# A change to a kernel

A Trainium2 kernel in raw Bass. Each change is traced through the code before it is run; then its result is given, and at the end why.

## The inputs

From the reference program:

~~~python
kernel_name = 'mk_flamingo_gated_d2_seqx_r8_11a623'
~~~

The reference program's inputs, by name, type and shape:

~~~text
x: float32 [16, 128, 128]
ctx_1024: float32 [16, 128, 128]
g_xattn: float32 [2]
g_ffn: float32 [2]
L0_xattn_Wq: float32 [128, 128]
L0_xattn_bq: float32 [128]
L0_xattn_Wk: float32 [128, 128]
L0_xattn_bk: float32 [128]
L0_xattn_Wv: float32 [128, 128]
L0_xattn_bv: float32 [128]
L0_xattn_Wo: float32 [128, 128]
L0_xattn_bo: float32 [128]
L0_ffn_router_w: float32 [128, 8]
L0_ffn_router_b: float32 [8]
L0_ffn_w1: float32 [8, 128, 1024]
L0_ffn_w2: float32 [8, 512, 128]
L1_xattn_w_q: float32 [128, 128]
L1_xattn_w_k: float32 [128, 128]
L1_xattn_w_v: float32 [128, 128]
L1_xattn_w_o: float32 [128, 128]
L1_ffn_W1: float32 [8, 128, 512]
L1_ffn_b1: float32 [8, 512]
L1_ffn_W2: float32 [8, 512, 128]
L1_ffn_b2: float32 [8, 128]
~~~

## The kernel

This version passes the check below. Parts that the changes do not touch are left out, as marked.

~~~python
import numpy as np
import concourse.bass as bass
from concourse import mybir
from contextlib import ExitStack
class Chain:
    def __init__(self, eng, sem):
        self.eng, self.sem, self.base, self.k, self.inside = eng, sem, 0, 0, None
    def link(self, ins):
        ins.then_inc(self.sem, 1)
        self.k += 1
        self.eng.wait_ge(self.sem, self.base + self.k)
    def enter(self, i, per):
        self.inside = (self.base + self.k, per)
        self.base, self.k = self.base + self.k + i * per, 0
    def leave(self, turns):
        start, per = self.inside
        assert self.k == per, (self.k, per)
        self.base, self.k, self.inside = start + per * turns, 0, None
# ... lines 19 to 39 left out
def build(nc, A, out):
# ... lines 41 to 43 left out
    NB, T, D = A["x"].shape
    H, HD = 16, 8
# ... lines 46 to 49 left out
    G, GB = 4, NB // 4
    GT = GB * T
    NTOK = NB * T
# ... lines 53 to 55 left out
    R = 4
    RW = 2 * R
    EPS = 1e-5
    NEWTON = 3
    ROUND = 1.5 * 2.0 ** 23
    PARTS = 3
    SK = PARTS * PARTS * HD
# ... lines 63 to 69 stand in the diff
    def sem(name):
        return ctx.enter_context(nc.semaphore(name))
    def bc(ap, at, n):
        shape = list(ap.shape)
        return ap.unsqueeze(at).broadcast_to(shape[:at] + [n] + shape[at:])
    def scratch(name, shape, dt=f32):
        return nc.dram_tensor(name, shape, dt, kind="Internal").ap()
    with ctx:
        band_d = scratch("band_d", (NB, 2 * T))
        kstack_d = scratch("kstack_d", (PARTS, PARTS, HD * H, NTOK), bf16)
        qparts_d = scratch("qparts_d", (PARTS, HD * H, NTOK), bf16)
        rows_d = {k: scratch(f"rows_{k}_d", (NTOK, D)) for k in "bd"}
        back_d = {k: scratch(f"back_{k}_d", (NTOK + K * T, D)) for k in "bd"}
        b2pair_d = scratch("b2pair_d", (NE, D))
        bank = [ctx.enter_context(nc.psum_tensor(f"bank{i}", [128, 512], f32)) for i in range(4)]
        pairA = ctx.enter_context(nc.psum_tensor("pairA", [128, 2, 512], f32))
        pairB = ctx.enter_context(nc.psum_tensor("pairB", [128, 2, 512], f32))
        bank += [pairA[:, 0, :], pairA[:, 1, :], pairB[:, 0, :], pairB[:, 1, :]]
        for i in range(4):
            bank[i] = bank[i][:, :]
        mTp = bank[0].bitcast(bf16)[0:SK, 0:T]
        ident = sb("ident", [128, 128])
# ... lines 92 to 98 stand in the diff
        first_of = sb("first_of", [128, NE])
        iota_p = sb("iota_p", [128, T])
        part = sb("part", [128, 1])
        spare = sb("spare", [128, KP])
        gates = sb("gates", [128, 4])
        tg = sb("tg", [128, 4])
        half_gate = sb("half_gate", [128, 1])
        wq0, wk0, wv0, wo0 = (sb(n, [128, 128]) for n in ("wq0", "wk0", "wv0", "wo0"))
        wq1, wk1, wv1, wo1 = (sb(n, [128, 128]) for n in ("wq1", "wk1", "wv1", "wo1"))
        bqk = sb("bqk", [1, 2, 128])
        bo_row = sb("bo_row", [1, 128])
        bv_col = sb("bv_col", [128, 1])
        rw = sb("rw", [128, NE])
        rb = sb("rb", [128, NE])
        len_row = sb("len_row", [1, 128])
        b2a = sb("b2a", [NE, D])
        b2b = sb("b2b", [NE, D])
        x = sb("x", [128, NB, D])
        xn = sb("xn", [128, NB, D])
        ctx_s = sb("ctx_s", [128, NB, D])
        big = sb("big", [128, NB, 128])
        ctxT = sb("ctxT", [128, NTOK])
        vals = sb("vals", [128, NB, D])
        vpad = sb("vpad", [128, 2, H // 2, 2, 3 * VW])
        qs = sb("qs", [SK, 2, H, 2 * T], bf16)
        ks = sb("ks", [SK, 2, H, 2 * T], bf16)
# ... lines 125 to 128 left out
        mparts = sb("mparts", [128, 2, SK], bf16)
        mrow = sb("mrow", [SK, 2, T], bf16)
        osb = sb("osb", [128, 2 * T])
        rl = sb("rl", [128, H])
        an = sb("an", [128, D])
        anT = sb("anT", [128, T])
        identb = sb("identb", [128, 128], bf16)
# ... lines 136 to 142 stand in the diff
        sm = sb("sm", [NB, 5, HD])
# ... lines 144 to 153 stand in the diff
        oh = sb("oh", [128, NB, NE])
        ohb = sb("ohb", [128, NB + 1, NE], bf16)
        r16 = sb("r16", [128, 8, NB])
        cnt = sb("cnt", [128, 3, NE])
        pre = sb("pre", [128, 4, 4 + NE])
        te_f = sb("te_f", [1, KD, NE])
        te_r = sb("te_r", [1, 3, KD])
# ... lines 161 to 167 left out
        b2r = sb("b2r", [128, R, D])
        xt = sb("xt", [128, R, D])
# ... lines 170 to 172 left out
        ysb = sb("ysb", [128, R, D])
        S = {}
        def s(name):
            if name not in S:
                S[name] = sem("s_" + name)
            return S[name]
        PE, DV, AC, SP, PO = [], [], [], [], []
# ... lines 180 to 185 left out
        MEAN, RSTD, NMR = (lnv[:, k, :] for k in (6, 3, 7))
        def stats(eng, b):
            return eng.bn_stats(st[:, b, :].rearrange("p a d -> p (a d)"), x[:, b, :].rearrange("p a d -> p (a d)"))
        def rstd(tag, last):
            def dve(eng):
                c = chain(eng, "dve")
                last(eng, c)
                me, mo, ve, vo = (st[:, :, k] for k in (1, 4, 2, 5))
                diff, total, var, y, t, u, mean, nmr = (lnv[:, k, :] for k in range(8))
                eng.tensor_tensor(diff, me, mo, ALU.subtract)
                eng.tensor_tensor(total, me, mo, ALU.add)
                c.link(eng.tensor_tensor(var, ve, vo, ALU.add))
                eng.tensor_scalar(mean, total, 0.5, None, ALU.mult)
                c.link(eng.tensor_tensor(t, diff, diff, ALU.mult))
                c.link(eng.scalar_tensor_tensor(u, t, D / 4.0, var, ALU.mult, ALU.add))
                c.link(eng.tensor_scalar(var, u, 1.0 / D, EPS, ALU.mult, ALU.add))
                c.link(eng.tensor_scalar(lni[:, :], var.bitcast(i32), 1, None, ALU.logical_shift_right))
                c.link(eng.tensor_scalar(y.bitcast(i32), lni[:, :], -1.0, float(0x5F3759DF), ALU.mult, ALU.add))
                for _ in range(NEWTON):
                    c.link(eng.tensor_tensor(t, y, y, ALU.mult))
                    c.link(eng.scalar_tensor_tensor(u, t, -0.5, var, ALU.mult, ALU.mult))
                    c.link(eng.scalar_tensor_tensor(y, u, 1.5, y, ALU.add, ALU.mult))
                eng.scalar_tensor_tensor(nmr, mean, -1.0, y, ALU.mult, ALU.mult).then_inc(s("rstd"), 1)
# ... lines 209 to 215 stand in the diff
                return eng.activation(xn[:, b, :], x[:, b, :], ACT.Identity, bias=NMR[:, b:b + 1], scale=RSTD[:, b:b + 1])
            before_ = dict(xn_made)
            for queue, name, one in ((DV, "D", dve), (AC, "A", act), (PO, "P", dve)):
                mine = [j for j in range(GB) if who[j] == name]
                if not mine:
                    continue
                xn_made[name] += G
# ... lines 223 to 228 stand in the diff
                queue.append(run)
            def ready(eng, g):
                for name in sorted(set(who)):
                    eng.wait_ge(s(f"xn{name}"), before_[name] + g + 1)
            return ready
        def warm(eng, bank_, n):
            for _ in range(n):
                eng.matmul(bank_, onesb[:, :], fill_b[:, :], start=True, stop=True)
        def load_x(eng, g):
            eng.dma_start(x[:, g * GB:(g + 1) * GB, :], A["x"][g * GB:(g + 1) * GB].rearrange("b t d -> t b d")).then_inc(s(f"x_in{g}"), 16)
        def loads_sp(eng):
            for g in range(G // 2):
                load_x(eng, g)
            for n, t in (("wv0", wv0), ("wo0", wo0), ("wq0", wq0), ("wk0", wk0)):
# ... lines 243 to 245 left out
            eng.dma_start(bo_row[:, :], A["bo"]).then_inc(s("w0"), 16)
            eng.dma_start(bv_col[:, :], A["bv"]).then_inc(s("w0"), 16)
# ... lines 248 to 250 left out
            eng.dma_start(rb[:, :], A["rb"].broadcast_to((128, NE))).then_inc(s("w1"), 16)
# ... lines 252 to 261 left out
        def loads_act(eng):
            for g in range(G // 2, G):
                load_x(eng, g)
            eng.dma_start(gates[:, :], A["gates"].broadcast_to((128, 4))).then_inc(s("gates"), 16)
            for g in range(G):
                eng.dma_start(ctx_s[:, g * GB:(g + 1) * GB, :], A["ctx"][g * GB:(g + 1) * GB].rearrange("b t d -> t b d")).then_inc(s(f"ctx{g}"), 16)
            eng.wait_ge(s("gates"), 16)
            eng.activation(tg[:, :], gates[:, :], ACT.Tanh).then_inc(s("tg"), 1)
        AC.append(loads_act)
        def consts(eng):
            eng.memset(onesb[:, :], 1.0)
            eng.memset(fill_b[:, :], 0.0).then_inc(s("fill"), 1)
            eng.memset(ident[:, :], 0.0).then_inc(s("c0"), 1)
# ... lines 275 to 287 stand in the diff
            eng.iota(iota_e[:, :], pattern=[[1, NE]], base=0, channel_multiplier=0, allow_small_or_imprecise_dtypes=True)
            eng.iota(iota_tile[:, :], pattern=[[1, KD]], base=0, channel_multiplier=0, allow_small_or_imprecise_dtypes=True)
            eng.iota(first_of[:, :], pattern=[[-T, NE]], base=T * (NE - 1), channel_multiplier=0, allow_small_or_imprecise_dtypes=True)
            eng.iota(iota_p[:, :], pattern=[[1, T]], base=0, channel_multiplier=0, allow_small_or_imprecise_dtypes=True)
            eng.iota(part[:, :], pattern=[[0, 1]], base=0, channel_multiplier=1, allow_small_or_imprecise_dtypes=True)
            eng.iota(spare[:, :], pattern=[[T, KP]], base=NTOK, channel_multiplier=1, allow_small_or_imprecise_dtypes=True)
# ... lines 294 to 309 stand in the diff
            eng.tensor_scalar(half_gate[:, :], tg[:, 3:4], 0.5, None, ALU.mult).then_inc(s("half_gate"), 1)
            eng.tensor_tensor(b2a[:, :], b2a[:, :], b2b[:, :], ALU.add).then_inc(s("b2pair"), 1)
            eng.wait_ge(s("half_gate"), 1)
            eng.wait_ge(s("b2pair"), 1)
            eng.tensor_scalar(b2a[:, :], b2a[:, :], half_gate[0:NE, :], None, ALU.mult).then_inc(s("b2pair"), 1)
            eng.wait_ge(s("b2pair"), 2)
            eng.dma_start(b2pair_d, b2a[:, :]).then_inc(s("b2pair_d"), 16)
            eng.wait_ge(s("b2pair_d"), 16)
        PO.append(consts)
        def a_stats(eng, c):
            for b in range(NB):
                if b % GB == 0:
                    eng.wait_ge(s(f"x_in{b // GB}"), 16)
# ... lines 323 to 332 stand in the diff
                i = eng.reduce_sum(sumsT[:, 1, g * GB:(g + 1) * GB], ctxT[:, g * GT:(g + 1) * GT].rearrange("p (b t) -> p b t", t=T), AX)
            i.then_inc(s("csum"), 1)
        DV.append(a_csum)
        def a_pe(eng):
            eng.wait_ge(s("fill"), 1)
            warm(eng, bank[7], WARM[0])
            eng.wait_ge(s("ident"), 1)
            for g in range(G):
                eng.wait_ge(s(f"ctx{g}"), 16)
                if g >= 2:
                    eng.wait_ge(s("ctxT"), g - 1)
# ... lines 344 to 360 stand in the diff
                eng.matmul(bank[6 + j][0:NB, 0:128], sumsT[:, j, :], w[:, :], start=True, stop=False)
# ... lines 362 to 372 stand in the diff
            for g in range(G):
# ... lines 374 to 392 stand in the diff
        def a_dve(eng):
            c = chain(eng, "dve")
            eng.wait_ge(s("qksum"), 1)
            c.link(eng.tensor_copy(ks_sb[:, :], bank[7][0:NB, 0:128]))
            c.link(eng.tensor_tensor(prod[:, :], bank[6][0:NB, 0:128], ks_sb[:, :], ALU.mult))
            c.link(eng.reduce_sum(sm[:, 0, :], prod[:, :].rearrange("p (h c) -> p c h", c=HD), AX))
            c.link(eng.reduce_max(sm[:, 1, 0:1], sm[:, 0, :], AX))
            eng.tensor_scalar(sm[:, 2, 0:1], sm[:, 1, 0:1], -1.0 / (H * T), None, ALU.mult).then_inc(s("corr"), 1)
            eng.wait_ge(s("corre"), 1)
            c.link(eng.reduce_sum(sm[:, 4, 0:1], sm[:, 3, :], AX))
            c.link(eng.reciprocal(sm[:, 4, 1:2], sm[:, 4, 0:1]))
            eng.wait_ge(s("consts"), 1)
            eng.tensor_scalar(band[:, T - HD:T], sm[:, 3, :], sm[:, 4, 1:2], None, ALU.mult)
            eng.tensor_scalar(band[:, 2 * T - HD:2 * T - 1], sm[:, 3, 0:HD - 1], sm[:, 4, 1:2], None, ALU.mult).then_inc(s("band"), 1)
        DV.append(a_dve)
        def a_pool(eng):
            eng.wait_ge(s("wvo"), 1)
            eng.wait_ge(s("xsum"), 1)
            eng.tensor_tensor(x[:, :, :], x[:, :, :], bc(bvo[:, :], 1, NB), ALU.add).then_inc(s("xb"), 1)
        PO.append(a_pool)
        def a_sp(eng):
# ... lines 414 to 417 left out
            for g in range(G):
                eng.dma_start(big[:, g * GB:(g + 1) * GB, :], src[:, g * GB:(g + 1) * GB, :]).then_inc(s(f"C{g}"), 16)
        SP.append(a_sp)
        first_weights(A["wts0"], range(3, NE))
        def k_act(eng):
            for g in range(G):
                eng.wait_ge(s("kr1"), g + 1)
                eng.activation(parts[:, g, 1, :], res[:, g % 2, :], ACT.Copy).then_inc(s("k2"), 1)
        AC.append(k_act)
        def k_dve(eng):
            def rest(g):
                eng.wait_ge(s("k2"), g + 1)
                eng.tensor_tensor(parts[:, g, 2, :], res[:, g % 2, :], parts[:, g, 1, :], ALU.subtract).then_inc(s("kp"), 1)
            for g in range(G):
# ... lines 432 to 435 left out
                eng.tensor_tensor(res[:, g % 2, :], bank[g], parts[:, g, 0, :], ALU.subtract).then_inc(s("kr1"), 1)
            rest(G - 2)
            rest(G - 1)
        DV.append(k_dve)
        def k_sp(eng):
            for g in range(G):
                eng.wait_ge(s("kp"), g + 1)
# ... lines 443 to 485 stand in the diff
                    def body(eng, steps=steps):
                        for f in steps:
                            f(eng)
                    deco(body)
        def nearest(eng, c, dst, src):
            c.link(eng.tensor_scalar(dst, src, ROUND, -ROUND, ALU.add, ALU.add))
        def floor_div(eng, c, dst, tmp, src, n, more=0):
            c.link(eng.tensor_scalar(tmp, src, 1.0 / n, (more + 0.5) / n - 0.5, ALU.mult, ALU.add))
            nearest(eng, c, dst, tmp)
        def values():
            def v_pe(eng):
                for g in range(G):
# ... lines 498 to 500 left out
                    for j in range(GB):
                        i = eng.matmul(bank[g % 2][:, j * 128:(j + 1) * 128], ctxT[:, g * GT + j * T:g * GT + (j + 1) * T], wv1[:, :],
# ... lines 503 to 506 left out
            def v_act(eng):
                for g in range(G):
                    eng.wait_ge(s("vproj"), g + 1)
                    eng.activation(vals[:, g * GB:(g + 1) * GB, :],
                                   bank[g % 2].rearrange("p (b d) -> p b d", b=GB), ACT.Copy).then_inc(s("v"), 1)
            AC.append(v_act)
        def route(tag, xn_ready, meanwhile=None):
            nth = "bd".index(tag) + 1
            def pe(eng):
                eng.wait_ge(s("oh"), nth)
                eng.matmul(bank[3][:, 0:(NB + 1) * NE], before[:, :], ohb[:, :, :].rearrange("p b e -> p (b e)"), start=True, stop=False)
                for b in range(NB):
                    i = eng.matmul(bank[3][:, (b + 1) * NE:(NB + 1) * NE].rearrange("p (b e) -> p b e", e=NE), onesb[:, :],
                                   bc(ohb[:, b, :], 1, NB - b), start=False, stop=(b == NB - 1))
# ... lines 521 to 524 left out
            def dve(eng):
# ... lines 526 to 528 left out
                c.link(eng.tensor_scalar(pre[:, 0, 4:4 + NE], cnt[:, 0, :], -1.0, 0.0, ALU.add, ALU.max))
                for n, d in enumerate((1, 2, 4)):
                    c.link(eng.tensor_tensor(pre[:, n + 1, 4:4 + NE], pre[:, n, 4:4 + NE], pre[:, n, 4 - d:4 + NE - d], ALU.add))
                rank = bank[3][:, 0:NB * NE].rearrange("p (b e) -> p b e", e=NE)
                c.link(eng.scalar_tensor_tensor(cnt[:, 2, :], pre[:, 3, 3:3 + NE], float(T), first_of[:, :], ALU.mult, ALU.add))
                c.link(eng.scalar_tensor_tensor(lw[:, 0, :, :], rank, float(T), bc(cnt[:, 2, :], 1, NB), ALU.is_ge, ALU.mult))
                c.link(eng.tensor_tensor(lw[:, 1, :, :], rank, lw[:, 0, :, :], ALU.add))
                c.link(eng.tensor_tensor(lw[:, 2, :, :], lw[:, 1, :, :], oh[:, :, :], ALU.mult))
                c.link(eng.reduce_sum(r16[:, 6, :], lw[:, 2, :, :], AX))
                c.link(eng.scalar_tensor_tensor(r16[:, 0, :], r16[:, 3, :], float(T), r16[:, 6, :], ALU.mult, ALU.add))
                slot, q, tile, place = (r16[:, k, :] for k in (0, 6, 7, 3))
                floor_div(eng, c, tile, q, slot, T)
                eng.tensor_tensor(ohk[:, :, 0, :], bc(iota_p[:, 0:KP], 1, NB), bc(tile, 2, KP), ALU.is_equal).then_inc(s("tile"), 1)
                c.link(eng.scalar_tensor_tensor(place, tile, -float(T), slot, ALU.mult, ALU.add))
                for half in (slice(0, NB // 2), slice(NB // 2, NB)):
                    eng.tensor_tensor(ohp[:, half, :], bc(iota_p[:, :], 1, NB // 2), bc(place[:, half], 2, T), ALU.is_equal).then_inc(s("hot"), 1)
                c.link(eng.tensor_tensor(te_f[:, :, :], bc(pre[0:1, 3, 4:4 + NE], 1, KD), bc(iota_tile[:, :], 2, NE), ALU.is_le))
                c.link(eng.reduce_sum(te_r[:, 0, :], te_f[:, :, :], AX))
                c.link(eng.tensor_scalar(te_r[:, 1, :], te_r[:, 0, :], float(NE - 1), None, ALU.min))
                eng.wait_ge(s("inv"), nth)
                c.link(eng.tensor_copy(inv[:, 0:3, :], bank[4][:, 0:3 * KP].rearrange("p (a k) -> p a k", a=3)))
                c.link(eng.scalar_tensor_tensor(inv[:, 3, :], inv[:, 2, :], float(T), inv[:, 1, :], ALU.mult, ALU.add))
                eng.tensor_copy(inv_i[:, 0, :], inv[:, 3, :]).then_inc(s("gather"), 1)
                c.link(eng.tensor_scalar(te_r[:, 0, :], te_r[:, 1, :], float(NE - 1), -float(NE), ALU.is_ge, ALU.mult))
                c.link(eng.scalar_tensor_tensor(te_r[:, 2, :], te_r[:, 1, :], 1.0, te_r[:, 0, :], ALU.add, ALU.add))
                eng.tensor_copy(te_i[:, 0, :], te_r[:, 1, :])
                eng.tensor_copy(te_i[:, 1, :], te_r[:, 2, :]).then_inc(s("te"), 1)
                c.link(eng.tensor_scalar(inv[:, 1, :], inv[:, 0, :], -1.0, 1.0, ALU.mult, ALU.add))
                c.link(eng.tensor_tensor(inv[:, 2, :], inv[:, 1, :], spare[:, :], ALU.mult))
                eng.tensor_tensor(inv_i[:, 1, :], inv[:, 3, :], inv[:, 2, :], ALU.add).then_inc(s("scatter"), 1)
            DV.append(dve)
            def pool(eng):
                eng.wait_ge(s("tile"), nth)
                eng.tensor_tensor(ohk[:, :, 1, :], ohk[:, :, 0, :], bc(part[:, 0:1].broadcast_to((128, KP)), 1, NB), ALU.mult)
                eng.tensor_tensor(ohk[:, :, 2, :], ohk[:, :, 0, :], bc(iota_p[:, 0:NB], 2, KP), ALU.mult).then_inc(s("hotk"), 1)
            PO.append(pool)
            def pe2(eng):
# ... lines 566 to 572 left out
                warm(eng, bank[5], WARM[3])
            PE.append(pe2)
            def sp(eng):
                v = rows_d[tag].rearrange("(b t) d -> t b d", t=T)
                for g in range(G):
                    xn_ready(eng, g)
                    eng.dma_start(v[:, g * GB:(g + 1) * GB, :], xn[:, g * GB:(g + 1) * GB, :]).then_inc(s("rows_" + tag), 16)
            SP.append(sp)
        class Tile:
            def __init__(self, j, k):
                self.j, self.at = j, k
                self.k, self.r, self.turn = Lin(j, R, k), k % R, Lin(j, 1, k // R)
                self.first, self.last = (j is None and k == n for n in (0, K - 1))
# ... lines 586 to 590 left out
        def tiles(step):
            def run(eng):
                for k in range(PEEL):
                    step(eng, Tile(None, k))
                with eng.Fori(0, TURNS) as j:
                    for k in range(PEEL, PEEL + R):
                        step(eng, Tile(j, k))
                for k in range(PEEL + TURNS * R, K):
# ... lines 599 to 605 stand in the diff
                eng.wait_ge(s("xbT"), g + 1)
                for b in range(g * GB, (g + 1) * GB):
                    i = eng.matmul(bank[6][:, b * NE:(b + 1) * NE], big[:, b, :], rw[:, :], start=True, stop=True)
                return i
            for g in range(G):
                ready_b(eng, g)
                if g >= 2:
                    eng.wait_ge(s("xbT"), g - 1)
                for j in range(GB):
                    i = eng.transpose(bank[g % 2][:, j * T:(j + 1) * T], xn[:, g * GB + j, :], ident[:, :])
                i.then_inc(s("xbTp"), 1)
                if g >= 1:
                    logits(g - 1)
            logits(G - 1).then_inc(s("logit"), 1)
        PE.append(b_pe)
# ... lines 621 to 627 stand in the diff
            eng.activation(lw[:, 1, :, :], lw[:, 0, :, :], ACT.Exp).then_inc(s("lexp"), 1)
        AC.append(b_act)
        def b_dve(eng):
            c = chain(eng, "dve")
            eng.wait_ge(s("logit"), 1)
            c.link(eng.tensor_tensor(logit[:, :, :], bank[6][:, 0:NB * NE].rearrange("p (b e) -> p b e", e=NE), bc(rb[:, :], 1, NB), ALU.add))
            c.link(eng.reduce_max(r16[:, 1, :], logit[:, :, :], AX))
            eng.tensor_tensor(lw[:, 0, :, :], logit[:, :, :], bc(r16[:, 1, :], 2, NE), ALU.subtract).then_inc(s("shifted"), 1)
            eng.wait_ge(s("consts"), 1)
            c.link(eng.tensor_tensor(oh[:, :, :], logit[:, :, :], bc(r16[:, 1, :], 2, NE), ALU.is_equal))
            c.link(eng.scalar_tensor_tensor(lw[:, 2, :, :], oh[:, :, :], -float(NE), bc(iota_e[:, :], 1, NB), ALU.mult, ALU.add))
            c.link(eng.tensor_reduce(r16[:, 2, :], lw[:, 2, :, :], AX, ALU.min))
            c.link(eng.tensor_scalar(r16[:, 3, :], r16[:, 2, :], float(NE), None, ALU.add))
            eng.tensor_tensor(ohb[:, 0:NB, :], bc(iota_e[:, :], 1, NB), bc(r16[:, 3, :], 2, NE), ALU.is_equal).then_inc(s("oh"), 1)
            c.link(eng.tensor_tensor(oh[:, :, :], bc(iota_e[:, :], 1, NB), bc(r16[:, 3, :], 2, NE), ALU.is_equal))
# ... lines 643 to 645 left out
            eng.tensor_scalar(maxp[:, :], r16[:, 5, :], tg[:, 2:3], None, ALU.mult).then_inc(s("maxp"), 1)
        DV.append(b_dve)
        route("b", ready_b, values)
        SP.append(k_sp)
        def experts(tag, wts, steps):
# ... lines 651 to 653 left out
            UP = 2 * F0 if gated else F1
# ... lines 655 to 669 left out
            def fetch_b2(eng, t, e):
                wait(eng, n["y"], t.k - R + 1)
                eng.dma_start(b2r[:, t.r, :], b2pair_d[e, :].broadcast_to((128, D))).then_inc(b2_in[t.r], 16)
            def weights(eng, t):
                if t.at < NE:
                    if not gated:
                        fetch_b2(eng, t, slice(t.at, t.at + 1))
                        if t.at == R - 1:
                            eng.wait_ge(n["yp"], 1)
                            fetch(eng, 0, slice(0, 1))
# ... lines 680 to 700 left out
            def turn_over(eng, t):
                wait(eng, n["xT"], t.k)
                wait(eng, xt_in[t.r], (t.turn + 1) * 16)
                eng.transpose(bank[0][:, 0:T], xt[:, t.r, :], ident[:, :]).then_inc(n["xTp"], 1)
# ... lines 705 to 719 left out
            def down(eng, t, j):
# ... lines 721 to 727 left out
                for c_ in range(CH):
                    o = WD - CH * D + c_ * D
                    i = eng.matmul(bank[1 + t.bank][:, 0:D], act[:, hb, c_, :], wring[:, slot, o:o + D],
                                   start=(j == 0 and c_ == 0), stop=(j == steps - 1 and c_ == CH - 1))
                i.then_inc(n["yp"], 1)
            def pe_step(eng, t):
                if t.first:
# ... lines 735 to 738 left out
                if not t.first:
# ... lines 740 to 746 left out
            def act_step(eng, t):
                for j in range(steps):
# ... lines 749 to 755 left out
                    else:
                        wait(eng, n["yp"], q - 1)
                        wait(eng, w_in[slot], (use + 1) * 16)
                        for c_ in range(CH // 2):
                            i = eng.activation(act[:, hb, c_, :], P[:, 0, c_ * T:(c_ + 1) * T], ACT.Relu,
                                               bias=wring[:, slot, UP + c_:UP + c_ + 1])
                        i.then_inc(n["half"], 1)
                    if gated and not t.first:
# ... lines 764 to 766 left out
            def y_copy(eng, t):
                wait(eng, n["yp"], (t.k + 1) * steps)
                wait(eng, y_out[t.r], t.turn * 16)
                eng.activation(ysb[:, t.r, :], bank[1 + t.bank][:, 0:D], ACT.Copy).then_inc(n["y"], 1)
            AC.append(tiles(act_step))
            def y_add(eng, t):
# ... lines 773 to 775 left out
                eng.scalar_tensor_tensor(ysb[:, t.r, :], bank[1 + t.bank][:, 0:D], half_gate[:, 0:1], b2r[:, t.r, :], ALU.mult, ALU.add)\
# ... lines 777 to 781 left out
            def dve_step(eng, t):
                if t.first:
                    xT(eng, t)
                for j in range(steps):
# ... lines 786 to 795 left out
                    else:
# ... lines 797 to 799 left out
                        for c_ in range(CH // 2, CH):
                            o = c_ - CH // 2
                            i = eng.tensor_scalar(act[:, hb, c_, :], P[:, 1, o * T:(o + 1) * T],
                                                  wring[:, slot, UP + c_:UP + c_ + 1], 0.0, ALU.add, ALU.max)
                        i.then_inc(n["act"], 1)
                        if j == 0:
                            if not t.last:
                                xT(eng, t.plus(1))
                            if not t.first:
# ... lines 809 to 811 left out
            DV.append(tiles(dve_step))
# ... lines 813 to 833 left out
            def sp_back(eng):
# ... lines 835 to 837 left out
                for g in range(G):
                    eng.dma_start(ctx_s[:, g * GB:(g + 1) * GB, :], v[:, g * GB:(g + 1) * GB, :]).then_inc(s(f"back{g}"), 16)
            SP.append(sp_back)
        experts("b", A["wts0"], 1)
        def b_pool(eng):
            c = chain(eng, "pool")
            eng.wait_ge(s("maxp"), 1)
            for g in range(G):
                eng.wait_ge(s(f"back{g}"), 16)
                mine = slice(g * GB + BY_POOL[0], g * GB + BY_POOL[-1] + 1)
                got = ctx_s[:, mine, :]
                c.link(eng.tensor_tensor(got, got, bc(maxp[:, mine], 2, D), ALU.mult))
                eng.tensor_tensor(x[:, mine, :], x[:, mine, :], got, ALU.add).then_inc(s("x2P"), 1)
        PO.append(b_pool)
        def b_dve2(eng):
            for g in range(G):
                eng.wait_ge(s(f"back{g}"), 16)
                for b in (g * GB + j for j in BY_DVE):
                    i = eng.scalar_tensor_tensor(x[:, b, :], ctx_s[:, b, :], maxp[:, b:b + 1], x[:, b, :], ALU.mult, ALU.add)
# ... lines 857 to 859 left out
                for j in range(GB):
                    i = stats(eng, slice(g * GB + j, g * GB + j + 1))
            chain(eng, "dve").link(i)
        DV.append(b_dve2)
        rstd("c", lambda eng, c: None)
        ready_c = normalise("c", "DDDA")
        def q_pe(eng):
            eng.wait_ge(s("back0"), 16)
            warm(eng, bank[7], WARM[4])
            def product(g):
# ... lines 870 to 872 left out
                eng.matmul(bank[2 + g % 2], wq1[:, :], big[:, g * GB:(g + 1) * GB, :].rearrange("p b t -> p (b t)"), start=True, stop=True)\
                   .then_inc(s("qproj"), 1)
            for g in range(G):
# ... lines 876 to 878 left out
                for j in range(GB):
                    i = eng.transpose(bank[g % 2][:, j * T:(j + 1) * T], xn[:, g * GB + j, :], ident[:, :])
# ... lines 881 to 884 left out
            warm(eng, bank[7], WARM[5])
        PE.append(q_pe)
        QS = HD ** -0.5
        def q_act(eng):
            for g in range(G + 2):
                if g < G:
                    eng.wait_ge(s("xcTp"), g + 1)
                    eng.activation(big[:, g * GB:(g + 1) * GB, :].rearrange("p b t -> p (b t)"), bank[g % 2], ACT.Copy).then_inc(s("xcT"), 1)
                if 1 <= g < G + 1:
                    eng.wait_ge(s("qproj"), g)
                    eng.activation(parts[:, g - 1, 0, :], bank[2 + (g - 1) % 2], ACT.Copy, scale=QS).then_inc(s("q1"), 1)
                if 1 <= g - 1:
                    eng.wait_ge(s("qr1"), g - 1)
                    eng.activation(parts[:, g - 2, 1, :], res[:, g % 2, :], ACT.Copy).then_inc(s("q2"), 1)
        AC.append(q_act)
        def q_dve(eng):
            def rest(g):
                eng.wait_ge(s("q2"), g + 1)
                eng.tensor_tensor(parts[:, g, 2, :], res[:, g % 2, :], parts[:, g, 1, :], ALU.subtract).then_inc(s("qp"), 1)
            for g in range(G):
# ... lines 905 to 908 left out
                eng.scalar_tensor_tensor(res[:, g % 2, :], bank[2 + g % 2], QS, parts[:, g, 0, :], ALU.mult, ALU.subtract).then_inc(s("qr1"), 1)
            rest(G - 2)
            rest(G - 1)
        DV.append(q_dve)
        BODY = 2 * GB
# ... lines 914 to 938 left out
        def c_sp(eng):
# ... lines 940 to 942 left out
            def load_keys(pair):
                v = kstack_d.rearrange("j i (d h) t -> (j i d) h t", h=H)
                eng.dma_start(ks[:, pair % 2, :, :], v[:, :, pair * 2 * T:(pair + 1) * 2 * T]).then_inc(s(f"qk{pair % 2}"), 16)
            def load_queries(pair):
                v = qparts_d.rearrange("i (d h) t -> (i d) h t", h=H)[:, :, pair * 2 * T:(pair + 1) * 2 * T]
                for j in range(PARTS):
                    eng.dma_start(qs[j * PARTS * HD:(j + 1) * PARTS * HD, pair % 2, :, :], v).then_inc(s(f"qk{pair % 2}"), 16)
            eng.wait_ge(s("kstack_d"), 16 * PARTS * G)
# ... lines 951 to 967 left out
        def c_pe(eng):
# ... lines 969 to 972 left out
            def step(eng, at):
                if at.on(0):
                    if at.r % 4 == 0:
                        wait(eng, s(f"qk{at.r // 4}"), (at.turn + 1) * (16 * (PARTS + 1)))
# ... lines 977 to 980 left out
                    if at.j is None and at.lo < 4:
                        warm(eng, bank[2], WARM[6])
# ... lines 983 to 1007 left out
                if at.r % 2 == 0 and at.on(6):
                    wait(eng, s("osb"), at.batch(4))
                    wait(eng, s("an"), at.batch(6))
                    for j in range(2):
                        i = eng.transpose(bank[2][:, j * 128:(j + 1) * 128], osb[:, j * 128:(j + 1) * 128], ident[:, :])
                    i.then_inc(s("oT"), 1)
                if at.r % 2 == 1 and at.on(7):
                    wait(eng, s("an"), at.batch(5))
                    wait(eng, s("x3"), at.batch(7))
                    eng.transpose(bank[3][:, 0:T], an[:, :], ident[:, :]).then_inc(s("anTp"), 1)
                if at.r % 2 == 0 and at.on(8):
                    wait(eng, s("anT"), at.batch(6))
                    eng.matmul(bank[3][:, T:T + D], anT[:, :], wo1[:, :], start=True, stop=True).then_inc(s("proj"), 1)
            units(step)(eng)
        PE.append(c_pe)
        def c_act(eng):
            def step(eng, at):
                if at.r % 2 == 1 and at.on(5):
                    wait(eng, s("O"), at.unit(3))
                    wait(eng, s("oT"), at.batch(5))
                    eng.activation(osb[:, :], bank[1][:, 0:2 * T], ACT.Copy).then_inc(s("osb"), 1)
                if at.on(2):
                    wait(eng, s("ST"), at.unit(1))
                    wait(eng, s("O"), at.unit(3))
                    eng.activation(prob[:, at.half(2), :, :].rearrange("p h t -> p (h t)"), pairB[:, :, :].rearrange("p a t -> p (a t)"), ACT.Exp)\
                       .then_inc(s("P"), 1)
                if at.on(1):
                    wait(eng, s("mT"), at.unit(0))
                    wait(eng, s("ST"), at.unit(2))
                    eng.activation(mrow[:, at.half(1), :], mTp, ACT.Copy).then_inc(s("mrow"), 1)
                if at.r % 2 == 1 and at.on(7):
                    wait(eng, s("anTp"), at.batch(5))
                    wait(eng, s("proj"), at.batch(7))
                    eng.activation(anT[:, :], bank[3][:, 0:T], ACT.Copy).then_inc(s("anT"), 1)
            units(step)(eng)
        AC.append(c_act)
        def c_dve(eng):
            def step(eng, at):
# ... lines 1046 to 1049 left out
                if at.r % 2 == 0 and at.on(6):
                    wait(eng, s("oT"), at.batch(4))
                    wait(eng, s("anTp"), at.batch(6))
                    v = bank[2][:, 0:H * VW].rearrange("p (h c) -> p h c", c=VW)
                    eng.reciprocal(rl[:, :], v[:, :, HD]).then_inc(s("rl"), 1)
                    wait(eng, s("rl"), at.batch(4))
                    eng.tensor_tensor(an[:, :].rearrange("p (h c) -> p h c", c=HD), v[:, :, 0:HD], bc(rl[:, :], 2, HD), ALU.mult)\
                       .then_inc(s("an"), 1)
                if at.r % 2 == 0 and at.on(8):
                    wait(eng, s("proj"), at.batch(6))
                    xb = x[:, ds(at.batch(8).value(), 1), :].rearrange("p a d -> p (a d)")
                    eng.tensor_tensor(xb, bank[3][:, T:T + D], xb, ALU.add).then_inc(s("x3"), 1)
                if at.r % 2 == 1 and at.on(9):
                    wait(eng, s("x3"), at.batch(9) + 1)
                    stats(eng, ds(at.batch(9).value(), 1)).then_inc(s("st_d"), 1)
            units(step)(eng)
        DV.append(c_dve)
        def c_pool(eng):
            c = chain(eng, "pool")
            eng.wait_ge(s("v"), G)
            def step(eng, at):
                if at.on(0):
# ... lines 1072 to 1074 left out
                    mp = mparts[:, at.half(0), 0:PARTS * HU].rearrange("p (i h) -> p i h", h=HU)
                    eng.tensor_tensor(mp[:, 0, :], zeros[:, :], m, ALU.subtract)
                    c.link(eng.tensor_tensor(rest, zeros[:, :], m, ALU.subtract))
                    c.link(eng.tensor_tensor(rest, rest, mp[:, 0, :], ALU.subtract))
                    c.link(eng.tensor_tensor(mp[:, 1, :], rest, zeros[:, :], ALU.subtract))
                    eng.tensor_tensor(mp[:, 2, :], rest, mp[:, 1, :], ALU.subtract).then_inc(s("mparts"), 1)
                if at.r % 2 == 1 and at.on(1):
                    b = at.batch(1)
                    wait(eng, s("O"), (b - 1) * 2)
                    eng.tensor_copy(vpad[:, at.pair(1), :, :, 0:HD].rearrange("p q o d -> p (q o) d"),
                                    vals[:, ds(b.value(), 1), :].rearrange("p a (h d) -> p (a h) d", h=H))\
# ... lines 1086 to 1090 left out
                for r in range(BODY):
                    step(eng, At(j, 1, r))
            c.leave(G - 1)
            step(eng, At(None, NU // BODY, 0))
        PO.append(c_pool)
        rstd("d", lambda eng, c: eng.wait_ge(s("st_d"), NB))
        ready_d = normalise("d", "AAAP")
# ... lines 1098 to 1106 stand in the diff
            nearest(eng, c, c_, b_)
            c.link(eng.tensor_tensor(up, c_, b_, ALU.is_gt))
            c.link(eng.tensor_tensor(c_, c_, up, ALU.subtract))
            c.link(eng.scalar_tensor_tensor(e_, d_, -1.0, c_, ALU.add, ALU.mult))
            floor_div(eng, c, c_, b_, e_, NE)
            c.link(eng.scalar_tensor_tensor(d_, c_, -float(NE), e_, ALU.mult, ALU.add))
            eng.tensor_tensor(ohb[:, 0:NB, :], bc(iota_e[:, :], 1, NB), bc(d_, 2, NE), ALU.is_equal).then_inc(s("oh"), 1)
            c.link(eng.tensor_tensor(oh[:, :, :], bc(iota_e[:, :], 1, NB), bc(d_, 2, NE), ALU.is_equal))
        DV.append(d_dve)
        route("d", ready_d)
        experts("d", A["wts1"], 2)
        def d_add(eng):
            for g in range(G):
                eng.wait_ge(s(f"back{g}"), 32)
                mine = slice(g * GB, (g + 1) * GB)
                eng.tensor_tensor(x[:, mine, :], x[:, mine, :], ctx_s[:, mine, :], ALU.add).then_inc(s("x4"), 1)
        DV.append(d_add)
        def d_out(eng):
            o = out.rearrange("b t d -> t b d")
            for g in range(G):
                eng.wait_ge(s("x4"), g + 1)
                eng.dma_start(o[:, g * GB:(g + 1) * GB, :], x[:, g * GB:(g + 1) * GB, :]).then_inc(s("out"), 16)
# ... lines 1129 to 1132 left out
def kernel(x, ctx_1024, g_xattn, g_ffn, L0_xattn_Wq, L0_xattn_bq, L0_xattn_Wk, L0_xattn_bk, L0_xattn_Wv, L0_xattn_bv,
# ... lines 1134 to 1144 left out
    arrays = {
        "x": a["x"], "ctx": a["ctx_1024"][:, ::-1, :],
        "gates": np.concatenate([a["g_xattn"], a["g_ffn"]]).reshape(1, 4),
        "wq0": rev(a["L0_xattn_Wq"].T), "wk0": rev(a["L0_xattn_Wk"].T), "wv0": a["L0_xattn_Wv"], "wo0": a["L0_xattn_Wo"].T,
# ... lines 1149 to 1163 left out
~~~

## The check

Each version is built for the chip and then run in the instruction-level simulator with its race detector on. The run must end, and the outputs must be finite and agree with the reference within bounds. A version can fail by a data race, a semaphore race, a deadlock, NaN or inf, wrong values, a read of memory that it has not written, or a refusal by the build. The simulator fills memory that was never written with NaN and refuses most reads of bytes that still belong to an earlier tile.

## Change 1, to the kernel above

~~~diff
--- before.py
+++ after.py
@@ -63,7 +63,7 @@
     HU = H // 2
     NU = 2 * NB
     VW = 16
-    WARM = (20, 22, 30, 20, 44, 30, 4)
+    WARM = (40, 6, 30, 20, 44, 30, 4)
     ctx = ExitStack()
     def sb(name, shape, dt=f32):
         return ctx.enter_context(nc.sbuf_tensor(name, shape, dt))
@@ -92,7 +92,6 @@
         before = sb("before", [128, 128], bf16)
         onesb = sb("onesb", [128, 128], bf16)
         onesf = sb("onesf", [128, 128])
-        onehot_b = sb("onehot_b", [128, NB, NB])
         pick = sb("pick", [SK, HU, T], bf16)
         iota_e = sb("iota_e", [128, NE])
         iota_tile = sb("iota_tile", [1, KD])
@@ -136,7 +135,6 @@
         st = sb("st", [128, NB, 6])
         lnv = sb("lnv", [128, 8, NB])
         lni = sb("lni", [128, NB], i32)
-        sums = sb("sums", [NB, 128])
         sumsT = sb("sumsT", [128, 2, NB])
         ks_sb = sb("ks_sb", [NB, 128])
         prod = sb("prod", [NB, 128])
@@ -144,10 +142,9 @@
         band = sb("band", [NB, 2 * T])
         wvo = sb("wvo", [128, 128])
         bvo = sb("bvo", [128, 128])
-        gt = sb("gt", [128, 2, 512])
         parts = sb("parts", [128, G, PARTS, GT], bf16)
         res = sb("res", [128, 2, GT])
-        ohr = sb("ohr", [128, NB, NB])
+        first = sb("first", [128, NB, 2])
         fill_b = sb("fill_b", [128, 512], bf16)
         logit = sb("logit", [128, NB, NE])
         lw = sb("lw", [128, 3, NB, NE])
@@ -209,7 +206,7 @@
                 eng.wait_ge(s("rstd"), "abcd".index(tag) + 1)
             DV.append(dve)
         xn_made = {name: 0 for name in "DAP"}
-        def normalise(tag, who):
+        def normalise(tag, who, made=None):
             def dve(eng, b):
                 return eng.tensor_scalar(xn[:, b, :], x[:, b, :], MEAN[:, b:b + 1], RSTD[:, b:b + 1], ALU.subtract, ALU.mult)
             def act(eng, b):
@@ -223,6 +220,8 @@
                 def run(eng, mine=mine, name=name, one=one):
                     eng.wait_ge(s("rstd"), "abcd".index(tag) + 1)
                     for g in range(G):
+                        if made:
+                            eng.wait_ge(s(made), g + 1)
                         for j in mine:
                             i = one(eng, g * GB + j)
                         i.then_inc(s(f"xn{name}"), 1)
@@ -275,13 +274,9 @@
             eng.wait_ge(s("c0"), 1)
             eng.affine_select(out=ident[:, :], in_=ident[:, :], compare_op=ALU.not_equal, fill=1.0,
                               base=0, pattern=[[-1, 128]], channel_multiplier=1).then_inc(s("ident"), 1)
-            eng.memset(onehot_b[:, :, :], 0.0).then_inc(s("c0"), 1)
-            eng.memset(onesf[:, :], 1.0)
+            eng.memset(onesf[:, :], 1.0).then_inc(s("onesf"), 1)
             eng.memset(zeros[:, :], 0.0)
-            eng.memset(len_row[:, :], float(T))
-            eng.wait_ge(s("c0"), 2)
-            eng.affine_select(out=onehot_b[:, :, :], in_=onehot_b[:, :, :], compare_op=ALU.not_equal, fill=1.0,
-                              base=0, pattern=[[1, NB], [-1, NB]], channel_multiplier=0).then_inc(s("onehot"), 1)
+            eng.memset(len_row[:, :], float(T)).then_inc(s("onesf"), 1)
             eng.memset(before[:, :], 1.0)
             eng.memset(pick[:, :, :], 0.0)
             eng.memset(mparts[:, :, :], 0.0)
@@ -294,16 +289,16 @@
             eng.memset(ohb[:, :, :], 0.0)
             eng.memset(pre[:, :, :], 0.0)
             eng.memset(band[:, :], 0.0).then_inc(s("c0"), 1)
-            eng.wait_ge(s("c0"), 3)
+            eng.wait_ge(s("c0"), 2)
             eng.affine_select(out=before[:, :], in_=before[:, :], compare_op=ALU.is_gt, fill=0.0,
                               base=0, pattern=[[1, 128]], channel_multiplier=-1)
             for i in range(PARTS):
                 eng.affine_select(out=pick[:, :, :], in_=pick[:, :, :], compare_op=ALU.not_equal, fill=1.0,
                                   base=-i * HU, pattern=[[-1, HU], [0, T]], channel_multiplier=1).then_inc(s("c0"), 1)
-                eng.wait_ge(s("c0"), 4 + i)
+                eng.wait_ge(s("c0"), 3 + i)
             eng.tensor_copy(identb[:, :], ident[:, :])
             eng.memset(vpad[:, :, :, :, :], 0.0).then_inc(s("c0"), 1)
-            eng.wait_ge(s("c0"), 4 + PARTS)
+            eng.wait_ge(s("c0"), 3 + PARTS)
             eng.memset(vpad[:, :, :, :, HD:HD + 1], 1.0).then_inc(s("consts"), 1)
             eng.wait_ge(s("w1"), 16 * 9)
             eng.wait_ge(s("tg"), 1)
@@ -323,10 +318,6 @@
                 i = stats(eng, slice(b, b + 1))
             c.link(i)
         rstd("a", a_stats)
-        def a_weights(eng):
-            eng.wait_ge(s("onehot"), 1)
-            eng.tensor_tensor(ohr[:, :, :], onehot_b[:, :, :], bc(RSTD, 2, NB), ALU.mult).then_inc(s("ohr"), 1)
-        DV.append(a_weights)
         def a_csum(eng):
             for g in range(G):
                 eng.wait_ge(s("ctxT"), g + 1)
@@ -344,17 +335,16 @@
                 for j in range(GB):
                     i = eng.transpose(bank[g % 2][:, j * T:(j + 1) * T], ctx_s[:, g * GB + j, :], ident[:, :])
                 i.then_inc(s("ctxTp"), 1)
-            eng.wait_ge(s("ohr"), 1)
+            eng.wait_ge(s("onesf"), 2)
+            eng.wait_ge(s("rstd"), 1)
+            eng.matmul(bank[4][:, 0:NB], onesf[:, :], NMR, start=True, stop=False, skip_group_check=True)
             for b in range(NB):
-                eng.matmul(bank[4][0:NB, 0:D], ohr[:, b, :], x[:, b, :], start=(b == 0), stop=False)
-            i = eng.matmul(bank[4][0:NB, 0:D], NMR, onesf[:, :], start=False, stop=True)
+                i = eng.matmul(bank[4][:, b:b + 1], x[:, b, :], RSTD[:, b:b + 1], start=False, stop=True, skip_group_check=True)
             i.then_inc(s("xsum"), 1)
             eng.wait_ge(s("w0"), 16 * 8)
-            eng.matmul(bank[3][:, 0:128], wv0[:, :], wo0[:, :], start=True, stop=True)
-            eng.matmul(bank[3][:, 128:256], bv_col[:, 0:1].broadcast_to((128, 128)), wo0[:, :], start=True, stop=False)
-            eng.matmul(bank[3][:, 128:256], onesf[0:1, :], bo_row[:, :], start=False, stop=True).then_inc(s("wvop"), 1)
-            eng.wait_ge(s("sums"), 1)
-            eng.transpose(bank[5][:, 0:NB], sums[:, :], ident[0:NB, 0:NB]).then_inc(s("sumsTp"), 1)
+            eng.matmul(bank[5][:, 0:128], wv0[:, :], wo0[:, :], start=True, stop=True)
+            eng.matmul(bank[5][:, 128:256], bv_col[:, 0:1].broadcast_to((128, 128)), wo0[:, :], start=True, stop=False)
+            eng.matmul(bank[5][:, 128:256], onesf[0:1, :], bo_row[:, :], start=False, stop=True).then_inc(s("wvop"), 1)
             eng.wait_ge(s("sumsT"), 1)
             eng.wait_ge(s("csum"), 1)
             for j, w in enumerate((wq0, wk0)):
@@ -362,11 +352,19 @@
                 i = eng.matmul(bank[6 + j][0:NB, 0:128], len_row[0:1, 0:NB], bqk[0:1, j, :], start=False, stop=True)
             i.then_inc(s("qksum"), 1)
             eng.wait_ge(s("ctxT"), G)
+            eng.wait_ge(s("wvo"), 1)
+            for g in range(G):
+                if g >= 2:
+                    eng.wait_ge(s("z"), g - 1)
+                for j in range(GB):
+                    b = g * GB + j
+                    i = eng.matmul(bank[4 + g % 2][:, j * D:(j + 1) * D], ctxT[:, b * T:(b + 1) * T], wvo[:, :], start=True, stop=True)
+                i.then_inc(s("zp"), 1)
             eng.wait_ge(s("w1"), 16 * 9)
-            eng.wait_ge(s("wvo"), 1)
             for g in range(G):
                 i = eng.matmul(bank[g], wk1[:, :], ctxT[:, g * GT:(g + 1) * GT], start=True, stop=True)
                 i.then_inc(s("kproj"), 1)
+            eng.wait_ge(s("z"), G)
             warm(eng, bank[5], WARM[1])
         PE.append(a_pe)
         def a_act(eng):
@@ -374,19 +372,19 @@
                 eng.wait_ge(s("ctxTp"), g + 1)
                 eng.activation(ctxT[:, g * GT:(g + 1) * GT], bank[g % 2], ACT.Copy).then_inc(s("ctxT"), 1)
             eng.wait_ge(s("xsum"), 1)
-            eng.activation(sums[:, :], bank[4][0:NB, 0:D], ACT.Copy).then_inc(s("sums"), 1)
+            eng.activation(sumsT[:, 0, :], bank[4][:, 0:NB], ACT.Copy).then_inc(s("sumsT"), 1)
             eng.wait_ge(s("wvop"), 1)
             eng.wait_ge(s("tg"), 1)
+            eng.activation(wvo[:, :], bank[5][:, 0:128], ACT.Copy, scale=tg[:, 0:1])
+            eng.activation(bvo[:, :], bank[5][:, 128:256], ACT.Copy, scale=tg[:, 0:1]).then_inc(s("wvo"), 1)
+            eng.wait_ge(s("corr"), 1)
+            eng.activation(sm[:, 3, :], sm[:, 0, :], ACT.Exp, bias=sm[:, 2, 0:1], scale=1.0 / (H * T)).then_inc(s("corre"), 1)
+            for g in range(G):
+                eng.wait_ge(s("zp"), g + 1)
+                eng.activation(vals[:, g * GB:(g + 1) * GB, :], bank[4 + g % 2].rearrange("p (b d) -> p b d", b=GB), ACT.Copy).then_inc(s("z"), 1)
             eng.wait_ge(s("w1"), 16 * 9)
-            eng.activation(wvo[:, :], bank[3][:, 0:128], ACT.Copy, scale=tg[:, 0:1])
-            eng.activation(bvo[:, :], bank[3][:, 128:256], ACT.Copy, scale=tg[:, 0:1]).then_inc(s("wvo"), 1)
-            eng.wait_ge(s("sumsTp"), 1)
-            eng.activation(sumsT[:, 0, :], bank[5][:, 0:NB], ACT.Copy).then_inc(s("sumsT"), 1)
             eng.activation(wo1[:, :], wo1[:, :], ACT.Copy, scale=tg[:, 1:2])
             for g in range(G):
-                if g == 2:
-                    eng.wait_ge(s("corr"), 1)
-                    eng.activation(sm[:, 3, :], sm[:, 0, :], ACT.Exp, bias=sm[:, 2, 0:1], scale=1.0 / (H * T)).then_inc(s("corre"), 1)
                 eng.wait_ge(s("kproj"), g + 1)
                 eng.activation(parts[:, g, 0, :], bank[g], ACT.Copy).then_inc(s("k1"), 1)
         AC.append(a_act)
@@ -443,43 +441,29 @@
                 for i in range(PARTS):
                     eng.dma_start(kstack_d[:, i, :, g * GT:(g + 1) * GT].rearrange("j p t -> p j t"), parts[:, g, :, :]).then_inc(s("kstack_d"), 16)
         def ctxmix_pe(eng):
-            def mixed(g):
-                eng.wait_ge(s("gt"), g + 1)
-                if g >= 2:
-                    eng.wait_ge(s("x1"), g - 1)
-                for j in range(GB):
-                    i = eng.matmul(bank[6 + g % 2][:, j * D:(j + 1) * D], gt[:, g % 2, j * T:(j + 1) * T], wvo[:, :], start=True, stop=True)
-                i.then_inc(s("mix"), 1)
+            eng.wait_ge(s("xb"), 1)
             for g in range(G):
                 eng.wait_ge(s(f"C{g}"), 16)
-                if g >= 2:
-                    eng.wait_ge(s("gt"), g - 1)
                 for j in range(GB):
                     b = g * GB + j
-                    i = eng.matmul(bank[4 + g % 2][:, j * T:(j + 1) * T], ctx_s[:, b, :], big[:, b, :], start=True, stop=True)
-                i.then_inc(s("gtp"), 1)
-                if g >= 1:
-                    mixed(g - 1)
-            mixed(G - 1)
+                    o = bank[4 + g][:, j * D:(j + 1) * D]
+                    eng.matmul(o, ident[:, :], x[:, b, :], start=True, stop=False)
+                    i = eng.matmul(o, big[:, b, :], vals[:, b, :], start=False, stop=True)
+                i.then_inc(s("mix"), 1)
         PE.append(ctxmix_pe)
-        def ctxmix_act(eng):
-            for g in range(G):
-                eng.wait_ge(s("gtp"), g + 1)
-                if g >= 2:
-                    eng.wait_ge(s("mix"), g - 1)
-                eng.activation(gt[:, g % 2, :], bank[4 + g % 2], ACT.Copy).then_inc(s("gt"), 1)
-        AC.append(ctxmix_act)
         def ctxmix_dve(eng):
-            eng.wait_ge(s("xb"), 1)
             for g in range(G):
                 eng.wait_ge(s("mix"), g + 1)
-                v = x[:, g * GB:(g + 1) * GB, :].rearrange("p b d -> p (b d)")
-                eng.tensor_tensor(v, bank[6 + g % 2], v, ALU.add).then_inc(s("x1"), 1)
-                eng.wait_ge(s("x1"), g + 1)
                 for j in range(GB):
-                    i = stats(eng, slice(g * GB + j, g * GB + j + 1))
+                    b = g * GB + j
+                    i = eng.bn_stats(st[:, b, :], bank[4 + g][:, j * D:(j + 1) * D])
             chain(eng, "dve").link(i)
         DV.append(ctxmix_dve)
+        def ctxmix_act(eng):
+            for g in range(G):
+                eng.wait_ge(s("mix"), g + 1)
+                eng.activation(x[:, g * GB:(g + 1) * GB, :], bank[4 + g].rearrange("p (b d) -> p b d", b=GB), ACT.Copy).then_inc(s("x1"), 1)
+        AC.append(ctxmix_act)
         def emit():
             with nc.Block() as block:
                 for deco, steps in ((block.tensor, PE), (block.vector, DV), (block.scalar, AC), (block.sync, SP), (block.gpsimd, PO)):
@@ -599,7 +583,7 @@
                     step(eng, Tile(None, k))
             return run
         rstd("b", lambda eng, c: None)
-        ready_b = normalise("b", "DDDA")
+        ready_b = normalise("b", "DDDA", "x1")
         def b_pe(eng):
             warm(eng, bank[2], WARM[2])
             def logits(g):
@@ -621,7 +605,7 @@
         def b_act(eng):
             for g in range(G):
                 eng.wait_ge(s("xbTp"), g + 1)
-                eng.wait_ge(s("gtp"), G)
+                eng.wait_ge(s("mix"), G)
                 eng.activation(big[:, g * GB:(g + 1) * GB, :], bank[g % 2].rearrange("p (b t) -> p b t", b=GB), ACT.Copy)\
                    .then_inc(s("xbT"), 1)
             eng.wait_ge(s("shifted"), 1)
@@ -1098,9 +1082,8 @@
         def d_dve(eng):
             c = chain(eng, "dve")
             a_, b_, c_, d_, e_, up = (r16[:, k, :] for k in range(6))
-            first = ohr[:, :, 0:2]
-            c.link(eng.tensor_tensor(first, x[:, :, 0:2], bc(MEAN, 2, 2), ALU.subtract))
-            c.link(eng.tensor_tensor(first, first, bc(RSTD, 2, 2), ALU.mult))
+            c.link(eng.tensor_tensor(first[:, :, :], x[:, :, 0:2], bc(MEAN, 2, 2), ALU.subtract))
+            c.link(eng.tensor_tensor(first[:, :, :], first[:, :, :], bc(RSTD, 2, 2), ALU.mult))
             c.link(eng.tensor_tensor(a_, first[:, :, 0], first[:, :, 1], ALU.add))
             eng.tensor_scalar(d_, a_, 0.0, 2.0, ALU.is_ge, ALU.mult)
             c.link(eng.scalar_tensor_tensor(b_, a_, -1.0, a_, ALU.mult, ALU.max))
~~~

### Trace

1. Hunks in order.
- `WARM`: entry 0 goes 20→40 and entry 1 goes 22→6 (banks 7 and 5).
- Removed: `onehot_b`, `sums`, `gt`, `ohr`. New: `first` [128, NB, 2].
- `normalise` gains `made`, a per-group wait before the reads of x.
- `consts`: the onehot block goes, semaphore `onesf` appears (2 increments), and `c0` is renumbered.
- `a_weights` removed.
- `a_pe`: x sums go straight to bank 4 [:, 0:NB], wvo to bank 5. A new z product uses banks 4/5 with `zp` and `z`, and there is a final wait on `z`.
- `a_act`: `sumsT` is copied directly; wvo, bvo and the exp move; new copies go to `vals`.
- `ctxmix_pe`: identity matmul plus mix into banks 4..7. `ctxmix_dve`: bn_stats from PSUM. `ctxmix_act`: writes x and increments `x1`.
- `normalise("b", "DDDA", "x1")`; `b_act` waits on `mix`; `d_dve` uses `first`.

2. `c0` counts. The ident memset gives 1 and the band memset gives 2, met by `wait_ge(s("c0"), 2)`. The pick loop gives 3, 4, 5 with waits `3 + i`. The vpad memset gives 6 and the wait is `3 + PARTS` = 6. Consistent. `onesf` reaches 2 after the onesf and len_row memsets, and PE waits for 2 before using either.

3. Is the new sum in bank 4 right? `matmul(bank[4][:, 0:NB], onesf, NMR, start=True)` places the sum over t of NMR[t,b] in every row d of column b and sets those bits. Each following matmul with `start=False` adds the sum over t of x[t,b,d]·rstd[t,b] into column b. The Trainium skill's PSUM page says that a matmul without the first flag adds where the bit is set, so the NB additions accumulate. The result is already d by b, which is what `sumsT[:, 0, :]` needs. RSTD and NMR are covered by `wait_ge(s("rstd"), 1)`.

4. Banks 4 and 5 before z. Bank 4 is read by ACT, which increments `sumsT`; PE waits for `sumsT` ≥ 1 before qksum. Bank 5 is read by the wvo and bvo copies, and PE waits for `wvo` ≥ 1 before the z product. z trips: g=0 bank 4, g=1 bank 5, g=2 bank 4 after `z` ≥ 1, g=3 bank 5 after `z` ≥ 2. The warm-up on bank 5 follows `z` ≥ G. These close.

5. Could the new order deadlock? ACT waits for `corr` before the z copies. `corr` needs `qksum`, which needs `sumsT` (ACT, earlier) and `csum` (DVE, after ctxT). PE issues qksum before z. PE's g=2 needs `z` ≥ 1, and ACT gives it after `zp` ≥ 1. ACT starts the kproj copies only after the z copies, and PE issues kproj without waiting for them. No cycle.

6. Values of the mix. Formerly (ctxᵀ·big)ᵀ·wvo; now bigᵀ·(ctx·wvo), the same product, plus ident·x for the residual. The residual x carries the bias through `xb`. Each identity matmul has `start=True`, which clears the bank's bits, but the groups in the other column slices are already finished and keep their data. `vals` is complete because `a_pe` ended on `z` ≥ G. Later `v_act` overwrites `vals` after `vproj`, an increment on matmuls queued behind the mix; the skill's TensorE page says matmuls complete in program order. Closed.

7. Banks 6 and 7 in `ctxmix_pe` (g=2, 3). `a_dve` reads them before producing `band`. How `C{g}` follows `band` lies in left-out lines 414-417, so this ordering is not fully visible.

8. x traffic. ACT writes x group g after `mix` ≥ g+1, so PE has read it. DVE normalisation waits for `made` = "x1" ≥ g+1. `big` is overwritten in `b_act` only after `mix` ≥ G. `first` is written by the first link of `d_dve` before it is read.

9. Two readers of one bank. `ctxmix_dve` waits for `mix` ≥ g+1 and runs `eng.bn_stats(st[:, b, :], bank[4 + g][:, ...])`. `ctxmix_act` waits for the same value and runs `eng.activation(x[...], bank[4 + g]...)`. Nothing orders the two. For g=0 both may read bank 4 on all 128 partitions at once. The skill's PSUM page states that a ScalarE read and a VectorE read of one bank × quadrant collide, reads against reads included. This is a bank conflict on the chip; whether the detector reports read against read is not shown.

10. Waits removed with the old blocks. The old `ctxmix_pe` waited for `gt` (ACT, queued after `k_act`) and for `x1` (DVE, queued after `k_dve`). The new one waits only for `xb` and `C{g}`. What did the old waits protect? kproj fills banks 0..3. ACT reads `bank[g]` into `parts[:, g, 0, :]`, and `k_dve` reads it in `eng.tensor_tensor(res[:, g % 2, :], bank[g], parts[:, g, 0, :], ALU.subtract)`. The PE queue after `ctxmix_pe` is `b_pe`, whose first line is `warm(eng, bank[2], WARM[2])`: 30 matmuls writing bank 2, with no wait in front.

11. Is there another path from the bank 2 reads to that warm-up? PE's waits after issuing kproj are:
- `z` ≥ G: ACT completes it before its kproj copies.
- `xb`: Pool, after `wvo` and `xsum`, both before kproj.
- `C0..C3`: SP loads queued in `a_sp`, ahead of `k_sp`. Their printed relation is to band, made in `a_dve`, which DVE runs before `k_dve`.

None implies `k1` ≥ 3 or `kr1` ≥ 3. In the old code `mixed(2)` waited for `x1` ≥ 1, which DVE incremented only after all of `k_dve`, and `gt` did the same for ACT. So the PE write of bank 2 is now unordered against both ACT's copy of `bank[2]` and DVE's subtraction from it. If ACT or DVE is late, the warm-up overwrites the key projection with zeros.

12. Banks 0 and 1 in `b_pe`: the transposes come after `ready_b`, which needs `xnD`, produced on DVE after `k_dve`, and `xnA`, produced on ACT after its copies. Those stay ordered. Only bank 2 lost its guard.

13. Weighing. The sums, the z product, the counts and the SBUF use hold up. The bank 2 overwrite is a missing ordering on every schedule, though in time the DMAs for `C{g}` may often hide it. The ACT/DVE reads of banks 4..7 are a second unordered pair. Both are the same class, and a detector working from ordering should report a PE write against a DVE or ACT read of bank 2. Forecast: a data race.

Verdict before the run: it fails with a data race (chance of passing: 14 in 100).

### Result

The version failed with a data race.

~~~text
PsumBankConflict: PSUM bank conflict (core 0): DVE READ(pairA) and the earlier Activation READ(pairA) both use PSUM bank 4, partitions 0-31, and nothing orders them: the earlier instruction is Activation instruction #30 and engine DVE is only synchronized with Activation instructions through #29.
Prior Instruction I-3602 : ACT Activation wait:S[s_mix]>=1 out=[dt.float32@x_set:[[2048, 128], [1, 512]]] in=[dt.float32@pairA_set:[[1024, 128], [1, 512]], 0, 1, 0] func=ActivationFunctionType.Copy  update:S[s_x1]++1
Current Instruction I-2458 : DVE BNStats wait:S[s_mix]>=1 out=[dt.float32@st_set:[[96, 128], [1, 6]]] in=[dt.float32@pairA_set:[[1024, 128], [1, 128]]] 
~~~

## Trying a fix

Step 9 found this: `ctxmix_dve` and `ctxmix_act` both wait only for `s_mix` ≥ 1, then read bank 4 (`pairA`). The existing `x1` can order DVE after ACT. Step 11's unguarded bank 2 warm-up needs mending too, by waiting for all `kr1` counts.

~~~diff
--- before.py
+++ after.py
@@ -454,5 +454,5 @@
         def ctxmix_dve(eng):
             for g in range(G):
-                eng.wait_ge(s("mix"), g + 1)
+                eng.wait_ge(s("x1"), g + 1)
                 for j in range(GB):
                     b = g * GB + j
@@ -586,4 +586,5 @@
         ready_b = normalise("b", "DDDA", "x1")
         def b_pe(eng):
+            eng.wait_ge(s("kr1"), G)
             warm(eng, bank[2], WARM[2])
             def logits(g):
~~~

`x1` rises when ACT has finished its copy of bank 4 + g, and ACT itself waited for `mix`, so both PSUM reads are ordered. `kr1` ≥ G follows every DVE subtraction and, likely through left-out `k1` waits, every ACT copy of banks 0 to 3. Neither wait closes a cycle: ACT needs only `kr1` and `mix`, both produced earlier. No count changes. The remaining risk is a left-out user of a removed wait. Chance of passing: 82 in 100.

The patched version passed the check.

The run confirms that the two hunks together pass; the `kr1` hunk was not tested alone, and the patched version was not run on a chip. The patch cures the fault. It rules out the overlap of the two reads within a group, which was the fault. The other order would do as well: ACT could instead wait for a new DVE count raised after each group's `bn_stats`. "ACT needs only `kr1` and `mix`" is too narrow: `a_act` also waits for `corr`, `zp` and `kproj`.

## Why change 1 failed

The deciding rule is in the message and the Trainium skill's PSUM page: two engines on one bank × quadrant must be ordered, reads against reads included. Before the change each bank had one reader in this phase: ACT copied banks 4 and 5 after `gtp`, and DVE added from banks 6 and 7 after `mix`.

A run on a chip could go wrong: the page reports an error status and mostly wrong data for colliding ScalarE and VectorE reads (this kernel on a chip: not run).

The trace in hindsight. The forecast was right. Step 9 found the reported fault. Step 13's ranking put the bank 2 overwrite ahead of step 9's pair, yet the run stopped at bank 4. PE issues `warm(eng, bank[2], WARM[2])` only after the whole mix, while the bank 4 readers start at `mix` ≥ 1. The result settles step 9's doubt, "whether the detector reports read against read is not shown": it does. The run ended at bank 4, so it neither confirms nor refutes the bank 2 gap of steps 10 and 11, which is likely only. Step 11 calls the relation of `C{g}` to `band` printed, but as step 7 says, it would lie in left-out lines 414-417. Without those lines, step 13's "a missing ordering on every schedule" is too firm. The patched version closes it with `eng.wait_ge(s("kr1"), G)`. Step 7 rested on left-out lines; the patched version's run reported nothing there.

To carry over. When a change makes a second engine read a PSUM bank directly, check that something orders the two engines on that bank and quadrant, even if both only read. When it removes waits, list the later bank writes that those waits guarded.
